# A change to a kernel

A Trainium2 kernel in Tile. Each change is traced through the code before it is run; then its result is given, and at the end why.

## The reference

~~~python
import numpy as np
import jax
import jax.numpy as jnp
def _softmax(x, axis=-1):
    return jax.nn.softmax(x, axis=axis)
def _gelu(x):
    return jax.nn.gelu(x, approximate=True)
def _silu(x):
    return jax.nn.silu(x)
def _sigmoid(x):
    return jax.nn.sigmoid(x)
def _layernorm(x, axis=-1, eps=1e-5):
    m = jnp.mean(x, axis=axis, keepdims=True)
    v = jnp.var(x, axis=axis, keepdims=True)
    return (x - m) / jnp.sqrt(v + eps)
def _scatter_add(tgt, idx, src, axis=0):
    return tgt.at[idx].add(src)
def _segment_sum(src, seg, n):
    return jax.ops.segment_sum(src, seg, n)
kernel_name = 'mk_conv_preact_d2_conv_nchw48_bc757a'
def setup_inputs(seed: int = 0):
    np.random.seed(seed)
    _w = jnp.asarray
    def _rec_inputs():
        import jax
        import jax.numpy as jnp
        _gk = jax.random.key(seed)
        x = -0.0004039 + 1 * jax.random.normal(jax.random.fold_in(_gk, 1), (32, 48, 64, 128), jnp.float32)
        return x
    x = _rec_inputs()
    def _L0_conv_setup():
        import jax, jax.numpy as jnp
        import numpy as np
        B, C, H, W = (32, 48, 64, 128)
        K = 5
        def _conv1d(x, w, b):
            y = jax.lax.conv_general_dilated(x, w, window_strides=(1,), padding=[(2, 2)], dimension_numbers=('NCH', 'OIH', 'NCH'))
            return y + b[None, :, None]
        key = jax.random.key(seed)
        ks = jax.random.split(key, 7)
        s = 0.02
        return {'x': jax.random.normal(ks[0], (B, C, H, W), dtype=jnp.float32), 'down_w': jax.random.normal(ks[1], (C, C, K), dtype=jnp.float32) * s, 'down_b': jax.random.normal(ks[2], (C,), dtype=jnp.float32) * s, 'right_w': jax.random.normal(ks[3], (C, C, K), dtype=jnp.float32) * s, 'right_b': jax.random.normal(ks[4], (C,), dtype=jnp.float32) * s, 'left_w': jax.random.normal(ks[5], (C, C, K), dtype=jnp.float32) * s, 'left_b': jax.random.normal(ks[6], (C,), dtype=jnp.float32) * s}
    _L0_conv_all = _L0_conv_setup()
    _L0_conv_in = {k: v for k, v in _L0_conv_all.items() if k in ('down_w', 'down_b', 'right_w', 'right_b', 'left_w', 'left_b', )}
    del _L0_conv_all
    def _L1_conv_setup():
        import jax, jax.numpy as jnp
        import numpy as np
        B, C, H, W = (32, 48, 64, 128)
        K = 5
        def _conv1d(x, w, b):
            y = jax.lax.conv_general_dilated(x, w, window_strides=(1,), padding=[(2, 2)], dimension_numbers=('NCH', 'OIH', 'NCH'))
            return y + b[None, :, None]
        key = jax.random.key(seed)
        ks = jax.random.split(key, 7)
        s = 0.02
        return {'x': jax.random.normal(ks[0], (B, C, H, W), dtype=jnp.float32), 'down_w': jax.random.normal(ks[1], (C, C, K), dtype=jnp.float32) * s, 'down_b': jax.random.normal(ks[2], (C,), dtype=jnp.float32) * s, 'right_w': jax.random.normal(ks[3], (C, C, K), dtype=jnp.float32) * s, 'right_b': jax.random.normal(ks[4], (C,), dtype=jnp.float32) * s, 'left_w': jax.random.normal(ks[5], (C, C, K), dtype=jnp.float32) * s, 'left_b': jax.random.normal(ks[6], (C,), dtype=jnp.float32) * s}
    _L1_conv_all = _L1_conv_setup()
    _L1_conv_in = {k: v for k, v in _L1_conv_all.items() if k in ('down_w', 'down_b', 'right_w', 'right_b', 'left_w', 'left_b', )}
    del _L1_conv_all
    return {
        "x": x,
        "L0_conv_down_w": _L0_conv_in["down_w"],
        "L0_conv_down_b": _L0_conv_in["down_b"],
        "L0_conv_right_w": _L0_conv_in["right_w"],
        "L0_conv_right_b": _L0_conv_in["right_b"],
        "L0_conv_left_w": _L0_conv_in["left_w"],
        "L0_conv_left_b": _L0_conv_in["left_b"],
        "L1_conv_down_w": _L1_conv_in["down_w"],
        "L1_conv_down_b": _L1_conv_in["down_b"],
        "L1_conv_right_w": _L1_conv_in["right_w"],
        "L1_conv_right_b": _L1_conv_in["right_b"],
        "L1_conv_left_w": _L1_conv_in["left_w"],
        "L1_conv_left_b": _L1_conv_in["left_b"],
    }
def reference(x, L0_conv_down_w, L0_conv_down_b, L0_conv_right_w, L0_conv_right_b, L0_conv_left_w, L0_conv_left_b, L1_conv_down_w, L1_conv_down_b, L1_conv_right_w, L1_conv_right_b, L1_conv_left_w, L1_conv_left_b):
    import jax
    import jax.numpy as jnp
    def _L0_conv_ref(x, down_w, down_b, right_w, right_b, left_w, left_b):
        import jax, jax.numpy as jnp
        import numpy as np
        B, C, H, W = (32, 48, 64, 128)
        K = 5
        def _conv1d(x, w, b):
            y = jax.lax.conv_general_dilated(x, w, window_strides=(1,), padding=[(2, 2)], dimension_numbers=('NCH', 'OIH', 'NCH'))
            return y + b[None, :, None]
        Bb, Cc, Hh, Ww = x.shape
        def step(w, b):
            def f(carry, inp):
                nxt = inp + _conv1d(carry, w, b)
                return (nxt, nxt)
            return f
        xs = jnp.moveaxis(x, 2, 0)
        d0 = xs[0]
        _, d_rest = jax.lax.scan(step(down_w, down_b), d0, xs[1:])
        D = jnp.concatenate([d0[None], d_rest], 0)
        seq = jnp.concatenate([D[Hh - 3::-1], D[Hh - 1:Hh]], 0)
        u0 = D[Hh - 1]
        _, u_rest = jax.lax.scan(step(down_w, down_b), u0, seq)
        U = jnp.concatenate([u0[None], u_rest], 0)[::-1]
        ws = jnp.moveaxis(jnp.moveaxis(U, 0, 2), 3, 0)
        r0 = ws[0]
        _, r_rest = jax.lax.scan(step(right_w, right_b), r0, ws[1:])
        R = jnp.concatenate([r0[None], r_rest], 0)
        l0 = R[Ww - 1]
        _, l_rest = jax.lax.scan(step(left_w, left_b), l0, R[Ww - 2::-1])
        L = jnp.concatenate([l0[None], l_rest], 0)[::-1]
        return jnp.moveaxis(L, 0, 3)
    def _L1_conv_ref(x, down_w, down_b, right_w, right_b, left_w, left_b):
        import jax, jax.numpy as jnp
        import numpy as np
        B, C, H, W = (32, 48, 64, 128)
        K = 5
        def _conv1d(x, w, b):
            y = jax.lax.conv_general_dilated(x, w, window_strides=(1,), padding=[(2, 2)], dimension_numbers=('NCH', 'OIH', 'NCH'))
            return y + b[None, :, None]
        Bb, Cc, Hh, Ww = x.shape
        def step(w, b):
            def f(carry, inp):
                nxt = inp + _conv1d(carry, w, b)
                return (nxt, nxt)
            return f
        xs = jnp.moveaxis(x, 2, 0)
        d0 = xs[0]
        _, d_rest = jax.lax.scan(step(down_w, down_b), d0, xs[1:])
        D = jnp.concatenate([d0[None], d_rest], 0)
        seq = jnp.concatenate([D[Hh - 3::-1], D[Hh - 1:Hh]], 0)
        u0 = D[Hh - 1]
        _, u_rest = jax.lax.scan(step(down_w, down_b), u0, seq)
        U = jnp.concatenate([u0[None], u_rest], 0)[::-1]
        ws = jnp.moveaxis(jnp.moveaxis(U, 0, 2), 3, 0)
        r0 = ws[0]
        _, r_rest = jax.lax.scan(step(right_w, right_b), r0, ws[1:])
        R = jnp.concatenate([r0[None], r_rest], 0)
        l0 = R[Ww - 1]
        _, l_rest = jax.lax.scan(step(left_w, left_b), l0, R[Ww - 2::-1])
        L = jnp.concatenate([l0[None], l_rest], 0)[::-1]
        return jnp.moveaxis(L, 0, 3)
    def _gn(v, G=16, eps=1e-5):
        B_, C_, H_, W_ = v.shape
        g = v.reshape(B_, G, C_ // G, H_, W_)
        m = jnp.mean(g, axis=(2, 3, 4), keepdims=True)
        s = jnp.var(g, axis=(2, 3, 4), keepdims=True)
        return ((g - m) / jnp.sqrt(s + eps)).reshape(v.shape)
    def _ln_c(v, eps=1e-6):
        m = jnp.mean(v, axis=1, keepdims=True)
        s = jnp.var(v, axis=1, keepdims=True)
        return (v - m) / jnp.sqrt(s + eps)
    def _ln_t(v, eps=1e-5):
        m = jnp.mean(v, axis=-1, keepdims=True)
        s = jnp.var(v, axis=-1, keepdims=True)
        return (v - m) / jnp.sqrt(s + eps)
    def _to_tokens(v):
        B_, C_, H_, W_ = v.shape
        return v.reshape(B_, C_, H_ * W_).transpose(0, 2, 1)
    def _from_tokens(t, like):
        B_, C_, H_, W_ = like.shape
        return t.transpose(0, 2, 1).reshape(B_, C_, H_, W_)
    x = x + _L0_conv_ref(_gn(x), L0_conv_down_w, L0_conv_down_b, L0_conv_right_w, L0_conv_right_b, L0_conv_left_w, L0_conv_left_b)
    x = x + _L1_conv_ref(_gn(x), L1_conv_down_w, L1_conv_down_b, L1_conv_right_w, L1_conv_right_b, L1_conv_left_w, L1_conv_left_b)
    return x
~~~

## The kernel

This version passes the check below. Parts that the changes do not touch are left out, as marked.

~~~python
from contextlib import ExitStack
import concourse.bass as bass
import concourse.tile as tile
from concourse import mybir
from concourse._compat import with_exitstack
F32 = mybir.dt.float32
AF = mybir.ActivationFunctionType
ALU = mybir.AluOpType
C = 48
ODD = 64
P = ODD + C
TAPS = 5
GROUPS = 16
GN_EPS = 1e-5
SIDES = (slice(0, C), slice(ODD, ODD + C))
GB = 8
E8 = 8
FULL = 128
NG = E8 * C // FULL
NQ = 4
LOAD = 16
DOWN, RIGHT, LEFT = range(3)
PIECES = (
# ... lines 24 to 34 left out
PRODUCTS = (
# ... lines 36 to 45 left out
BORDER = 2 * C
COLUMNS = {(0, 2, 1): BORDER, (2, 0, -1): BORDER, (0, 1, 0): FULL - C // 3}
# ... lines 48 to 65 left out
WEIGHT_RUNS = weight_runs()
PHASES = (
# ... lines 68 to 80 left out
JOINED = (8, 9)
# ... lines 82 to 90 left out
):
    nc = tc.nc
    B, _, H, W = x.shape
    NK = W // E8
    NH = H // E8
    KQ = NK // NQ
    WQ = W // NQ
    N = NK * GB
    RUN = KQ * GB
    LINE = E8 * RUN
    UNIT = NH * LINE
    SLOT = 2 * NG * UNIT
    HALF = H // 2
    NGRP = B // GB
    BN = 512
    CHANNEL = H * W * GB
    PAD = 1024
    WEIGHTS = NG * NG * FULL
    PR = C * H // FULL
    NBN = PR * W // BN
    assert N == FULL and SLOT == NG * HALF * N and SLOT == 6 * UNIT
    assert GB * PR * W == 2 * SLOT and PR % E8 == 0
    cpool = ctx.enter_context(tc.tile_pool(name="cpool", bufs=1))
    stat_pool = ctx.enter_context(tc.tile_pool(name="stat", bufs=1))
    dram = ctx.enter_context(tc.tile_pool(name="dram", bufs=1, space=bass.MemoryType.DRAM))
    ps_step = ctx.enter_context(
        tc.tile_pool(name="ps_step", bufs=1, space=bass.MemoryType.PSUM)
    )
    ps_rows = ctx.enter_context(
        tc.tile_pool(name="ps_rows", bufs=1, space=bass.MemoryType.PSUM)
    )
    ps_stat = ctx.enter_context(
        tc.tile_pool(name="ps_stat", bufs=1, space=bass.MemoryType.PSUM)
    )
    def const(shape, name):
        return cpool.tile(shape, F32, tag=name, name=name)
# ... lines 127 to 144 left out
    def kept(name):
        return [
            dram.tile([C, CHANNEL + PAD], F32, tag=f"{name}{g}", name=f"{name}{g}")[:, 0:CHANNEL]
            for g in range(NGRP)
        ]
    source = [
        [
            dram.tile([E8 * NQ, C, UNIT], F32, tag=f"xin{g}", name=f"xin{g}")
            if g
            else dram.tile([C, H, NQ, LINE], F32, tag=f"xin{g}", name=f"xin{g}")
            for g in range(NGRP)
        ],
        [
            dram.tile([NQ, NH, E8 * C, LINE], F32, tag=f"mid{g}", name=f"mid{g}")
# ... lines 159 to 162 left out
    taps = [
        [dram.tile([C, TAPS, C], F32, tag=f"taps{i}{j}", name=f"taps{i}{j}") for j in range(3)]
        for i in range(2)
    ]
    spill = [
        dram.tile([2 * NG, FULL, UNIT], F32, tag=f"spill{i}", name=f"spill{i}")
        for i in range(4)
    ]
    HELD = (2, 1, 0)
    held = {
        (j, half): dram.tile([NG, FULL, UNIT], F32, tag=f"held{j}{half}", name=f"held{j}{half}")
# ... lines 174 to 176 left out
    def by_row(t, e, h0, h1, q):
        t = t.rearrange("c (i q a e n) -> e a c i q n", i=E8, q=NQ, a=NH, e=E8)[e, h0 // E8]
        t = t[:, h0 % E8 : h0 % E8 + h1 - h0]
        return t.rearrange("c i q n -> c (i q) n") if q is None else t[:, :, q]
    def x_by_row(t, e, h0, h1):
        t = t.rearrange("(i q) c (a e n) -> e a c i q n", i=E8, a=NH, e=E8)[e, h0 // E8]
        return t[:, h0 % E8 : h0 % E8 + h1 - h0].rearrange("c i q n -> c (i q) n")
    def x_by_col(t, e, j):
        return t[e * NQ + j]
    def natural_row(t, e, h0, h1):
        return t.rearrange("c h q (e n) -> e c (h q) n", e=E8)[e, :, h0 * NQ : h1 * NQ]
    def natural_put(t, r):
        t = t.rearrange("c (a i) q n -> i (c a) (q n)", i=E8)[r % E8]
        return t.rearrange("(p r) n -> r p n", r=PR // E8)[r // E8]
    def natural_col(t, e, j):
        return t.rearrange("c (a i) q n -> i q c a n", i=E8)[e, j]
    def by_quarter(t, e, h0, h1, q):
        t = t[q].rearrange("a (i c) (e n) -> e c (a i) n", i=E8, e=E8)
        return t[e, :, h0:h1]
    def by_unit(t, o, j):
        at = [(o * FULL, 0, FULL)]
        if o == NG - 1:
            at = [(6 * C, 0, 2 * C), (5 * C + C // 3, 2 * C, FULL)]
        t = t[j].rearrange("a m n -> m a n")
        return [(t[r : r + p1 - p0], p0, p1) for r, p0, p1 in at]
    def by_line(t):
        return t.rearrange("p (a n) -> p a n", a=NH)
    def x_put(t, r):
        t = t.rearrange("(i q) c (a n) -> i (c a) q n", i=E8, a=NH)[r % E8]
        return t.rearrange("(p r) q n -> r p q n", r=PR // E8)[r // E8]
    def by_col(t, e, j):
        return t.rearrange("c (i q n) -> i q c n", i=E8, q=NQ)[e, j]
    def dma(dst, src, queue=None):
        (queue or nc.sync).dma_start(dst, src)
# ... lines 211 to 213 left out
    def in_order(fn, *args):
# ... lines 215 to 217 left out
        for ins in traced[n:]:
            if ins.engine in tail:
                tc.add_manual_dep(
# ... lines 221 to 227 left out
            if ins.engine in queues and "DMA" in ins.opcode:
                if fn in together and "queue" in tail:
                    tc.add_manual_dep(
# ... lines 231 to 239 left out
    def pieces(o):
        return [(e, c0, c1, p0) for e, c0, c1, g, p0 in PIECES if g == o]
    coeffs = {}
    def slots(k):
        return (0, 1, 2) if k % 2 == 0 else (2, 1, 0)
    def load_weights(key: str, layer: int, way: int, dma=dma):
        t = taps[layer][way]
        for j in range(TAPS):
            d, si = divmod(TAPS - 1 - j, 2)
            dma(t[:, j], w[SIDES[si], layer, way, d, SIDES[0]])
        nc.gpsimd.memset(wt[key], 0.0)
        for c0, c1, i, p0, at, to, n in WEIGHT_RUNS:
            dma(
                wt[key][p0 : p0 + c1 - c0, i, to : to + n],
                t[c0:c1].rearrange("c k m -> c (k m)")[:, at : at + n],
            )
    def sided(t):
        return t.rearrange("(c s) n -> s c n", s=2)
    def blocks(t, n):
        nc.vector.memset(t, 1.0 / E8)
        for base, step in ((0, 1), (E8 - 1, -1)):
            nc.gpsimd.affine_select(
                t,
                t,
                pattern=[[-step * E8, GROUPS], [0, n]],
                compare_op=ALU.is_ge,
                fill=0.0,
                base=base,
                channel_multiplier=step,
            )
    def load_row_masks():
        for e, c0, c1, o, p0 in PIECES:
            dma(mask_in[p0 : p0 + c1 - c0, o], mask[c0:c1, SIDES[0]])
    def make_masks():
        blocks(mask_x.rearrange("p (g n) -> p g n", g=GROUPS), E8)
        each = mask_in[:, 0]
        blocks(each.rearrange("p (g n) -> p g n", g=GROUPS), C // GROUPS)
        for e, c0, c1, o, p0 in PIECES:
            nc.gpsimd.tensor_copy(maskp[:, o, p0 : p0 + c1 - c0], each[:, c0:c1])
    def spread_row_masks():
        by = C // GROUPS
        for n in range(E8):
            nc.gpsimd.tensor_scalar(
                mask_r.rearrange("p o (g n) -> p n o g", n=E8)[:, n],
                mask_in.rearrange("p o (g n) -> p n o g", n=by)[:, 0],
                2.0 / E8,
                None,
                ALU.mult,
            )
    def stat_tile(shape, name, key):
        return stat_pool.tile(shape, F32, tag=name, name=f"{name}_{key}")
    def scaling(key, layer, g, averages, masks, slack=0):
# ... lines 292 to 295 left out
        def average(ps, *terms):
            for k, rhs in enumerate(terms):
                for i in range(n):
                    nc.tensor.matmul(
                        ps,
                        masks[i],
                        rhs[:, i],
                        start=k == 0 and i == 0,
                        stop=k == len(terms) - 1 and i == n - 1,
                    )
        def expand(ps, *terms):
            for o in range(NG):
                for k, rhs in enumerate(terms):
                    nc.tensor.matmul(
                        ps[:, o], maskp[:, o], rhs, start=k == 0, stop=k == len(terms) - 1
                    )
        def small(name):
            return stat_tile([FULL, NG, GB], name, key)
        ps = ps_stat.tile([FULL, 2 * NG + 2, GB], F32, tag="ps_stat", name=f"ps_{key}")
        average(ps[:, 0], mean_p)
        yield
        scale, offset = (
            stat_pool.tile(
# ... lines 319 to 346 left out
            nc.vector.tensor_tensor(offset, mean, scale, ALU.mult)
            nc.vector.tensor_scalar(offset, offset, -1.0, None, ALU.mult)
            return
        mean_s = small("mean")
        if n > 1:
            mean_c = stat_tile([FULL, GB], "mean_c", key)
            nc.vector.tensor_copy(mean_c, ps[:, 0])
            yield
            expand(mean, mean_c)
            yield
            nc.vector.tensor_tensor(dev, mean_p, mean, ALU.subtract)
            nc.vector.tensor_copy(mean_s, mean)
        else:
            nc.vector.tensor_tensor(dev, mean_p, ps[:, 0:1], ALU.subtract)
        pool.tensor_tensor(dev, dev, dev, ALU.mult)
        if n == 1:
            pool.tensor_tensor(dev, dev, var_p, ALU.add)
        yield
        for _ in range(slack):
            yield
        if n == 1:
            expand(var, dev[:, 0])
        else:
            average(ps[:, 1 + NG], dev, var_p)
            yield
            var_c = stat_tile([FULL, GB], "var_c", key)
            nc.vector.tensor_copy(var_c, ps[:, 1 + NG])
            yield
            expand(var, var_c)
        yield
        var_s = small("var")
        nc.vector.tensor_scalar(var_s, var, GN_EPS, None, ALU.add)
        std = small("std")
        nc.scalar.activation(std, var_s, AF.Sqrt)
        if n == 1:
            expand(mean, mean_p[:, 0])
        yield
        if n == 1:
            nc.vector.tensor_copy(mean_s, mean)
        yield
        for _ in range(slack):
            yield
        r0 = std
        nc.vector.reciprocal(r0, std)
        t0 = spare
        pool.tensor_tensor(t0, var_s, r0, ALU.mult)
        pool.tensor_tensor(t0, t0, r0, ALU.mult)
        yield
        pool.tensor_scalar(t0, t0, -0.5, 1.5, ALU.mult, ALU.add)
        pool.tensor_tensor(scale, r0, t0, ALU.mult)
        pool.tensor_tensor(offset, mean_s, scale, ALU.mult)
        pool.tensor_scalar(offset, offset, -1.0, None, ALU.mult)
    class InputStats:
        def __init__(self, key, nv):
            self.nv = nv
            self.mv = stat_tile([FULL, 1, GB, 2], "mv_x", key)
            if nv:
                self.st = stat_tile([FULL, nv, NBN * 6], "bn", key)
            if nv < GB:
                self.sum, self.neg, self.dev2 = (
                    stat_tile([FULL, GB, NBN], f"{n}_x", key)[:, nv:] for n in ("sum", "neg", "dev2")
                )
        def take(self, i, nat, b):
            for n in range(nat.shape[-1] // BN):
                at = slice(6 * (i + n), 6 * (i + n + 1))
                nc.vector.bn_stats(self.st[:, b, at], nat[:, b, n * BN : (n + 1) * BN])
        def aggregate(self, b):
            nc.vector.bn_aggr(self.mv[:, 0, b], self.st[:, b])
        def take_others(self, i, nat):
            k = nat.shape[-1] // BN
            for square in (False, True):
                for b in range(self.nv, GB):
                    for n in range(k):
                        at = b - self.nv, slice(i + n, i + n + 1)
                        piece = nat[:, b, n * BN : (n + 1) * BN]
                        if square:
                            nc.scalar.activation(
                                junk,
                                piece,
                                AF.Square,
                                bias=self.neg[:, at[0], at[1]],
                                accum_out=self.dev2[:, at[0], at[1]],
                            )
                        else:
                            nc.scalar.activation(
                                junk,
                                piece,
                                AF.Identity,
                                accum_out=self.sum[:, at[0], at[1]],
                            )
                if not square:
                    at = slice(i, i + k)
                    nc.scalar.mul(self.neg[:, :, at], self.sum[:, :, at], -1.0 / BN)
        def __call__(self, key, slack):
            mv = self.mv
            pool = nc.gpsimd if slack else nc.vector
            yield
            if self.nv < GB:
                n = GB - self.nv
                mean = stat_tile([FULL, GB], "mean_x", key)[:, 0:n]
                nc.vector.tensor_reduce(mean, self.sum, mybir.AxisListType.X, ALU.add)
                nc.vector.tensor_scalar(mean, mean, 1.0 / (NBN * BN), None, ALU.mult)
                nc.vector.tensor_copy(mv[:, 0, self.nv :, 0], mean)
                yield
                dev = self.neg
                pool.tensor_tensor(
                    dev, dev, mean.unsqueeze(2).to_broadcast([FULL, n, NBN]), ALU.add
                )
                pool.tensor_tensor(dev, dev, dev, ALU.mult)
                yield
                pool.tensor_scalar(self.dev2, self.dev2, 1.0 / BN, None, ALU.mult)
                pool.tensor_tensor(dev, dev, self.dev2, ALU.add)
                for _ in range(slack):
                    yield
                var = stat_tile([FULL, GB], "var_x", key)[:, 0:n]
                nc.vector.tensor_reduce(var, dev, mybir.AxisListType.X, ALU.add)
                nc.vector.tensor_scalar(mv[:, 0, self.nv :, 1], var, 1.0 / NBN, None, ALU.mult)
                yield
            self.result = mv[:, :, :, 0], mv[:, :, :, 1]
    class ResultStatsV:
        def __init__(self, key):
            self.st = stat_tile([FULL, NG * GB, NQ * 6], "bn", key)
        def take(self, j, g, nat, b):
            view = nat.rearrange("p (n b) -> p b n", b=GB)
            nc.vector.bn_stats(self.st[:, g * GB + b, 6 * j : 6 * (j + 1)], view[:, b])
        def __call__(self, key, slack):
            mv = stat_tile([FULL, NG, GB, 2], "mv_r", key)
            for g in range(NG):
                for b in range(GB):
                    nc.vector.bn_aggr(mv[:, g, b], self.st[:, g * GB + b])
                yield
            self.result = mv[:, :, :, 0], mv[:, :, :, 1]
    class ResultStatsA:
        def __init__(self, key):
            self.sum, self.neg, self.dev2 = (
                stat_tile([FULL, NG * GB, NQ], n, key) for n in ("sum", "neg", "dev2")
            )
        def take(self, j, g, nat):
            n = UNIT // GB
            view = nat.rearrange("p (n b) -> p b n", b=GB)
            at = slice(g * GB, (g + 1) * GB)
            for b in range(GB):
                i = g * GB + b
                nc.scalar.activation(
                    junk[:, 0:n], view[:, b], AF.Identity, accum_out=self.sum[:, i, j : j + 1]
                )
            nc.scalar.mul(self.neg[:, at, j], self.sum[:, at, j], -1.0 / n)
            for b in range(GB):
                i = g * GB + b
                nc.scalar.activation(
                    junk[:, 0:n],
                    view[:, b],
                    AF.Square,
                    bias=self.neg[:, i, j : j + 1],
                    accum_out=self.dev2[:, i, j : j + 1],
                )
        def __call__(self, key, slack):
            n = UNIT // GB
            pool = nc.gpsimd if slack else nc.vector
            mean = stat_tile([FULL, NG * GB], "mean_r", key)
            nc.vector.tensor_reduce(mean, self.sum, mybir.AxisListType.X, ALU.add)
            nc.vector.tensor_scalar(mean, mean, 1.0 / (NQ * n), None, ALU.mult)
            yield
            dev = self.neg
            pool.tensor_tensor(
                dev, dev, mean.unsqueeze(2).to_broadcast([FULL, NG * GB, NQ]), ALU.add
            )
            pool.tensor_tensor(dev, dev, dev, ALU.mult)
            yield
            pool.tensor_scalar(self.dev2, self.dev2, 1.0 / n, None, ALU.mult)
            pool.tensor_tensor(dev, dev, self.dev2, ALU.add)
            for _ in range(slack):
                yield
            var = stat_tile([FULL, NG * GB], "var_r", key)
            nc.vector.tensor_reduce(var, dev, mybir.AxisListType.X, ALU.add)
            nc.vector.tensor_scalar(var, var, 1.0 / NQ, None, ALU.mult)
# ... lines 523 to 526 left out
    def flat(b):
        return x[b].rearrange("c h w -> (c h w)").rearrange("(p m) -> p m", p=FULL)
    def take_in(g, r0, nat):
        n = nat.shape[-1] // W
        src = x[g * GB : (g + 1) * GB].rearrange("b c h w -> b (c h w)")
        src = src.rearrange("b (p m) -> p b m", p=FULL)
        dma(nat, src[:, :, r0 * W : (r0 + n) * W])
    def permute(nat, r0, perm, engines):
        rows = perm.shape[-1] // (W * GB)
        src = nat.rearrange("p b (r q k e) -> p r q e k b", q=NQ, k=KQ, e=E8)
        dst = perm.rearrange("p (r q e k b) -> p r q e k b", r=rows, q=NQ, e=E8, b=GB)
        for i in range(rows * NQ):
            r, q = divmod(i, NQ)
            eng = engines[i * len(engines) // (rows * NQ)]
            copy = eng.copy if eng is nc.scalar else eng.tensor_copy
            copy(dst[:, r, q], src[:, r0 + r, q])
    def put_out(g, r, perm):
        n = perm.shape[-1] // (W * GB)
        for i in range(n):
            one = perm[:, i * W * GB : (i + 1) * W * GB]
            if g:
                dma(x_put(source[0][g], r + i), one.rearrange("p (q n) -> p q n", q=NQ))
            else:
                dma(natural_put(source[0][g], r + i), one)
    def row_views(k):
        return [slot[i].rearrange("p (o h n) -> p o h n", o=NG, h=HALF) for i in slots(k)]
    def place(k, h):
        first = k
        while first in JOINED:
            first -= 1
        since = k - first
        turned = (since + 1) // 2 % 2 if h < HALF else since % 2
        c = h % HALF // E8
        return HALF // E8 - 1 - c if turned else c
    def rows_at(k, h0, h1):
        places = sorted(place(k, h) for h in range(h0, h1, E8))
        at = places[0] * E8 + h0 % E8
        assert h0 // HALF == (h1 - 1) // HALF and places[-1] - places[0] == len(places) - 1
        return row_views(k)[h0 // HALF][:, :, at : at + h1 - h0]
    def row(k, h):
        return rows_at(k, h, h + 1)[:, :, 0]
# ... lines 568 to 603 left out
    def scale_rows(k, h0, h1, groups=range(NG)):
        _, layer, g = PHASES[k]
        scale, offset = coeffs[layer, g]
        view = rows_at(k, h0, h1).rearrange("p o h (k b) -> p o b (h k)", b=GB)
        for o in groups:
            for b in range(GB):
                args = view[:, o, b], scale[:, o, b : b + 1], offset[:, o, b : b + 1]
                nc.scalar.activation(
                    args[0], args[0], AF.Identity, bias=args[2], scale=args[1]
                )
    def scale_at_once(k, h0, h1, eng, o0=0, o1=NG):
        _, layer, g = PHASES[k]
        view = rows_at(k, h0, h1)[:, o0:o1]
        view = view.rearrange("p o h (k b) -> p o (h k) b", b=GB)
        for t, op in zip(coeffs[layer, g], (ALU.mult, ALU.add)):
            t = t[:, o0:o1].unsqueeze(2).to_broadcast([FULL, o1 - o0, (h1 - h0) * NK, GB])
            eng.tensor_tensor(view, view, t, op)
    UNITS = [(g, half) for g in range(NG) for half in range(2)]
    def quarter(k, j):
        return slot[slots(k)[j % 3]].rearrange("p (o s n) -> p s o n", s=2, o=NG)
    def load_unit(k, j, i, a0=0, a1=NH, e0=0, e1=E8, queue=None):
        _, layer, pair = PHASES[k]
        o, half = UNITS[i]
        part = slice(a0 * LINE, a1 * LINE)
        for e, c0, c1, p0 in pieces(o):
            if not e0 <= e < e1:
                continue
            dma(
                quarter(k, j)[p0 : p0 + c1 - c0, half, o, part],
                by_col(ups[layer][2 * pair + half], e, j)[c0:c1, part],
                queue,
            )
    turns = [0]
    def send_row(k, h, wanted):
        here = row(k - 1, h)
        for e, c0, c1, o, p0 in PIECES:
            if e not in wanted:
                continue
            for i, d0, d1, to, q0 in PIECES:
                a, b = max(c0, d0), min(c1, d1)
                if i != h or a >= b:
                    continue
                turns[0] += 1
                dma(
                    quarter(k, 0)[q0 + a - d0 : q0 + b - d0, 1, to, e * RUN : (e + 1) * RUN],
                    here[p0 + a - c0 : p0 + b - c0, o, 0:RUN],
                    nc.scalar if turns[0] % 2 else nc.sync,
                )
    def send_rest(k, wanted):
        for e in wanted:
            for h in range(E8 - 1, -1, -1):
                send_row(k, h, (e,))
    together += [send_row, send_rest]
    def hold_queue(k):
        nc.scalar.copy(junk[:, BN - 1 :], quarter(k, 0)[:, 0, 0, RUN : RUN + 1])
    def spill_unit(k, i, back):
        _, layer, pair = PHASES[k]
        o, half = UNITS[i]
        here, there = quarter(k, 0)[:, half, o], spill[2 * layer + pair][i]
        if back:
            dma(here, there)
        else:
            dma(there, here)
# ... lines 667 to 680 left out
    def add_residual(k, j, i, nat, eng=nc.gpsimd):
        o, half = UNITS[i]
        unit = quarter(k, j)[:, half, o]
        eng.tensor_tensor(unit, unit, nat, ALU.add)
    def keep_result(k, j, i):
        _, layer, pair = PHASES[k]
        o, half = UNITS[i]
        for there, p0, p1 in by_unit(source[1][2 * pair + half], o, j):
            dma(there, by_line(quarter(k, j)[:, half, o])[p0:p1])
    def by_image(t):
        return t.rearrange("p (a e k b) -> p a b k e", a=NH, e=E8, b=GB)
    def by_w(t):
        return t.rearrange("p (a b k e) -> p a b k e", a=NH, b=GB, e=E8)
    def permute_unit(k, j, i, perm, engines):
        o, half = UNITS[i]
        src = by_image(quarter(k, j)[:, half, o])
        for a in range(NH):
            eng = engines[a % len(engines)]
            copy = eng.copy if eng is nc.scalar else eng.tensor_copy
            copy(by_w(perm)[:, a], src[:, a])
    def in_output(j, g, e):
        t = out[g * GB : (g + 1) * GB].rearrange("b c (a e) w -> e (c a) b w", e=E8)
        return t[e, :, :, j * WQ : (j + 1) * WQ]
    def store_result(k, j, i, perm):
        pair = PHASES[k][2]
        o, half = UNITS[i]
        for n, (e, c0, c1, p0) in enumerate(pieces(o)):
            dst = in_output(j, 2 * pair + half, e)[c0 * NH : c1 * NH]
            src = perm[p0 : p0 + c1 - c0].rearrange("p (a b n) -> p a b n", a=NH, b=GB)
            queue = nc.scalar if n % 2 and k == len(PHASES) - 1 else nc.sync
            dma(dst.rearrange("(c a) b n -> c a b n", a=NH), src, queue)
    def hold_result(j, i, perm):
        o, half = UNITS[i]
        dma(held[j, half][o], perm, nc.scalar)
    def let_result(j, half, e):
        src = held[j, half].rearrange("o p (a b n) -> (o p a) b n", a=NH, b=GB)
        for n, c0, c1, g, p0 in PIECES:
            if n == e:
                at = (g * FULL + p0) * NH
                dma(in_output(j, half, e)[c0 * NH : c1 * NH], src[at : at + (c1 - c0) * NH])
    def step(key, weights, b_at, src, inp, dst, whole, part, turn=lambda t: t):
        ps = [
            ps_step.tile([FULL, 2 * N], F32, tag=f"step{o}", name=f"step{o}_{key}")
            for o in range(NG)
        ]
        left = [sum(1 for p in PRODUCTS if p[1] == o) for o in range(NG)]
        seen = [0] * NG
        for i, o, s in PRODUCTS:
# ... lines 729 to 750 left out
        def part(t, s):
            return t[:, max(0, s) * GB : N + min(0, s) * GB]
# ... lines 753 to 762 left out
    def beside(a, b):
        shift = b.offset - a.offset
        assert a.ap == b.ap and shift > 0
        return bass.AP(a.tensor, a.offset, [a.ap[0], (shift, 2), *a.ap[1:]])
    def lines(t):
        return t.rearrange("p (m b) -> p m b", b=GB)
# ... lines 769 to 771 left out
        def both(u, d, o):
            u, d = lines(u[:, o]), lines(d[:, o])
            return beside(*((u, d) if first else (d, u)))
        def inp(o):
            if hu:
                return both(row(ku, hu - 1), row(kd, hd), o)
            pair = lines(last.rearrange("p (o n) -> p o n", o=NG)[:, o]), lines(row(kd, hd)[:, o])
            return pair if first else pair[::-1]
        def part(t, s):
            return t[:, max(0, s) : NK + min(0, s)]
# ... lines 782 to 794 left out
        def col(v):
            kb, e = divmod(v, E8)
            j, kk = divmod(kb, KQ)
            view = slot[slots(k)[j % 3]].rearrange(
                "p (o m e k b) -> p o e k m b", o=NG, e=E8, k=KQ, b=GB
            )
            return lambda o: view[:, o, e, kk]
        def part(t, s):
            t = t.rearrange("p (s a) b -> p s a b", s=2)
            return t[:, :, max(0, s) : NH + min(0, s)] if s else t
        step(
            f"{layer}{pair}{'drl'[way]}{v1}",
            wt["right" if way == RIGHT else "left"],
            (layer, way),
            col(v0),
            col(v1),
            col(v1),
            lambda ps: ps[:, 0:N].rearrange("p (m b) -> p m b", b=GB),
            part,
        )
    def scans(k):
        if PHASES[k][0] == "rows":
            if k not in JOINED:
                for h in range(1, H):
                    yield 1, lambda h=h: row_step(k, h, row(k, h - 1), row(k, h), "d")
            end = last.rearrange("p (o n) -> p o n", o=NG)
            for h in range(H - 2, -1, -1):
                if k + 1 in JOINED:
                    yield 2, lambda h=h: two_row_step(k, h, k + 1, H - 1 - h)
                else:
                    yield 1, lambda h=h: row_step(
                        k, h, row(k, h + 1), row(k, h - 1) if h else end, "u"
                    )
        else:
            for v in range(1, W):
                yield 1, lambda v=v: col_step(k, RIGHT, v - 1, v)
            for v in range(W - 2, -1, -1):
                yield 1, lambda v=v: col_step(k, LEFT, v + 1, v)
    agenda = []
    def at(t, fn, *args):
        agenda.append((t, len(agenda), fn, args))
    def spread(t, gen, every):
        def go(t):
            if next(gen, "end") != "end":
                at(t + every, go, t + every)
                agenda.sort(key=lambda a: a[:2])
        at(t, go, t)
    def plan_input(g, times, work, lag, nats, perms):
        stats = InputStats(f"x{g}", 0)
        rows = nats[0].shape[-1] // W
        ahead, pieces_of = len(nats), rows * W // BN
        per = rows * W * GB // perms[0].shape[-1]
        for j, t in enumerate(times):
            nat = nats[j % ahead]
            if g > 1:
                at(t - 7, take_in, g, rows * j, nat)
            for i in range(per):
                perm, r = perms[i % len(perms)], i * rows // per
                at(t + i * work / per, permute, nat, r, perm, [nc.gpsimd])
                at(t + i * work / per + 4, put_out, g, rows * j + r, perm)
            at(t + lag, stats.take_others, pieces_of * j, nat)
            if g == 1 and j + ahead < len(times):
                at(t + 7, take_in, g, rows * (j + ahead), nat)
        t += work + lag + (0, 2, 2, 5)[g]
        spread(t, scaling(f"x{g}", 0, g, stats, x_masks, (0, 0, 8, 0)[g]), 1)
    def plan_rows(k, t0, prev):
        down, up = (2 if k in JOINED else 1), (2 if k + 1 in JOINED else 1)
        t_up = t0 + down * (H - 1)
        if k == 1:
            ahead, scaled = (-34, -18, -3, 12), (-12, -2, 17, 33)
        elif prev == "cols":
            ahead, scaled = (-28, -12, 4, 20), (-13, 3, 19, 35)
        else:
            ahead, scaled = (-54, -43, 0, 11), (-22, -8, 16, 30)
            if not PHASES[k][1]:
                ahead = (-46, -32, 0, 11)
        if k in JOINED:
            for i in range(H // E8):
                h, t = i * E8, t0 + 2 * i * E8
                for o in range(NG):
                    at(t - 34 + 2 * o, take_rows, k, h, h + E8, o)
                at(t - 17, scale_rows, k, h, h + E8)
        elif k:
            for i in range(4):
                if PHASES[k][1]:
                    for o in range(NG):
                        t = t0 + ahead[i] - 2 + 3 * o
                        at(t, take_rows, k, i * LOAD, (i + 1) * LOAD, o)
                else:
                    at(t0 + ahead[i], move_rows, k, i * LOAD, (i + 1) * LOAD, False)
                at(t0 + scaled[i], scale_rows, k, i * LOAD, (i + 1) * LOAD)
        cuts = list(range(0, H + 1, E8))
        following = PHASES[k + 1][0] == "cols"
        seam = following and follows(k + 1)
        if seam:
            cuts = cuts[2:]
            end = t_up + up * (H - 1)
            at(end - E8, move_rows, k, E8, 2 * E8, True, 0)
            for h in range(E8 - 1, -1, -1):
                at(end - h, send_row, k + 1, h, range(0, E8 // 2))
            at(end, send_rest, k + 1, range(E8 // 2, E8))
            for q in range(1, NQ):
                at(end + 0.1 if q == 1 else end + 1.6, move_rows, k, 0, 2 * E8, True, q)
        for h0, h1 in zip(cuts, cuts[1:]):
            t = t_up + up * (H - 1 - h0)
            if k == 0:
                t += 16 if h0 >= HALF else 68
            elif up == 2:
                t += 1
            elif not following:
                t = t_up + 29 + 5 * (H - h1) / E8 + (34 if h1 <= HALF else 0)
            at(t, move_rows, k, h0, h1, True)
        at(
            t_up,
            nc.gpsimd.tensor_copy,
            last.rearrange("p (o n) -> p o n", o=NG),
            row(k, H - 1),
        )
    def follows(k):
        _, layer, pair = PHASES[k]
        return PHASES[k - 1] == ("rows", layer, 2 * pair + 1)
    def plan_cols(k, t0, prev):
        _, layer, pair = PHASES[k]
        n = 2 * NG
        after = prev == "cols"
        if follows(k):
            at(t0 + 1.2, hold_queue, k)
        for i in range(n):
            if follows(k) and UNITS[i][1] == 1:
                other = nc.gpsimd
                at(t0 - 31 + i, load_unit, k, 0, i, 4, NH, 0, E8, other)
# ... lines 926 to 965 left out
                    at(max(direct[u - n][0] + 3, t - 21), load_residual, k, j, i, nat)
                at(t, add_residual, k, j, i, nat)
                at(t + 4, keep_result, k, j, i)
                unit = quarter(k, j)[:, half, o]
                if half == 0:
                    for b in range(GB):
                        at(t + 5 + b, stats[0].take, j, o, unit, b)
                else:
                    at(t + 1, stats[1].take, j, o, unit)
            else:
                at(t, add_residual, k, j, i, nat)
                at(t + 2.5, permute_unit, k, j, i, nat, (nc.gpsimd, nc.scalar, nc.scalar))
                if final or j not in HELD:
                    at(t + 4.5, store_result, k, j, i, nat)
                else:
                    at(t + 4.5, hold_result, j, i, nat)
                if final and j == 1:
                    at(t + 4.7, load_residual, k, 0, i, last_tiles(k)[i])
                if u >= 2 and u - 2 + n < len(direct):
                    at(t + 4.6, load_residual, k, *direct[u - 2 + n][1:], tiles[(u - 2) % n])
        if layer == 0:
            t = units[-1][0] + (14 if pair else 70)
            g = 2 * pair
            spread(t, scaling(f"r{g}", 1, g, stats[0], r_masks, 8), 1)
            spread(t + 20, scaling(f"r{g + 1}", 1, g + 1, stats[1], r_masks, 8), 1)
        if layer:
            at(left + 10, nc.scalar.copy, junk[:, BN - 1 :], quarter(k, 3)[:, 0, 0, RUN - 1 : RUN])
        if layer and not final:
            todo = [(j, half, e) for j in HELD for half in range(2) for e in range(E8)]
            for n, what in enumerate(todo):
                at(end + 63 + 1.9 * n, let_result, *what)
        if final:
            at(end + 4, last_results, k)
    def last_tiles(k):
        s = slot[slots(k)[2]].rearrange("p (i n) -> p i n", i=2 * NG)
        return [s[:, i] for i in range(2 * NG)]
    def last_results(k):
        for i, nat in enumerate(last_tiles(k)):
            perm = (*(stage[:, n] for n in range(4)), *spare_tiles)[i]
            add_residual(k, 0, i, nat, nc.vector)
            permute_unit(k, 0, i, perm, (nc.scalar, nc.gpsimd, nc.vector))
            store_result(k, 0, i, perm)
    starts, end = [], 0
    for k, (kind, *_) in enumerate(PHASES):
        n = (H if kind == "rows" else W) - 1
        starts.append(end - 2 * n if k in JOINED else end)
        end = starts[-1] + (2 if k in JOINED else 1) * n + (2 if k + 1 in JOINED else 1) * n
    for k, (kind, layer, _) in enumerate(PHASES):
        (plan_rows if kind == "rows" else plan_cols)(k, starts[k], PHASES[k - 1][0])
    def wide_nat(i0, n):
        return arena[:, i0 : i0 + GB * n * W].rearrange("p (b m) -> p b m", b=GB)
    tiles = [stage[:, i] for i in range(4)]
    nats1 = [wide_nat(2 * SLOT + i * UNIT * 2, 4) for i in range(4)]
    plan_input(1, [starts[0] + 44 + 7.5 * j for j in range(6)], 5, 1, nats1, tiles[2:4])
    nats = [wide_nat(3 * SLOT, 4)]
    times = [starts[1] + 28 + 16 * j for j in range(3)]
    times += [starts[2] + 60 + 13 * j for j in range(3)]
    plan_input(2, times, 6, 6, nats, tiles[2:4])
    times = [starts[2] + 106 + 13 * j for j in range(3)]
    times += [starts[3] + 42 + 13 * j for j in range(3)]
    plan_input(3, times, 6, 6, nats, tiles[2:4])
    def more_weights(key, layer, way):
        load_weights(key, layer, way)
    at(starts[1] + 20, load_row_masks)
    at(starts[1] + 40, spread_row_masks)
    at(starts[1] + 50, more_weights, "right", 0, RIGHT)
    at(starts[1] + 54, more_weights, "left", 0, LEFT)
    at(starts[3] + 50, more_weights, "down1", 1, DOWN)
    at(starts[6] + 50, more_weights, "right", 1, RIGHT)
    at(starts[6] + 54, more_weights, "left", 1, LEFT)
    def first_group():
        def aside(dst, src):
            dma(dst, src, nc.scalar)
        shift = wt["left"].rearrange("p i n -> p (i n)")
        start = 7 * C // 3
        span = 2 * FULL + start - C // 3 - ODD
        SETS = ((0, C), (ODD, ODD + C))
        def selects(piece, s=0):
            e, c0, c1, o, p0 = piece
            at = s * (span + FULL)
            at += span if c0 and p0 else start - p0 + c0
            return shift[:, at : at + FULL]
        rows = PR // 2
        four = E8 // 2
        n = W * GB
        parts = [wide_nat(SLOT + i * SLOT, rows) for i in range(2)]
        top = wide_nat(3 * SLOT, four)
        turned = stage[:, 2:4].rearrange("p i n -> p (i n)").rearrange("p (r n) -> p r n", n=n)
        stats = InputStats("x0", GB)
        free = WEIGHTS + 2 * n
        zeros = early[:, free : free + NG * FULL + 6]
        free += NG * FULL + 6
        kernel = early[:, free : free + TAPS * C + 6]
        def load_kernel():
            nc.vector.memset(kernel, 0.0)
            nc.vector.memset(zeros, 0.0)
            for j in range(TAPS):
                d, si = divmod(TAPS - 1 - j, 2)
                to = kernel[0:C, j * C : (j + 1) * C]
                dma(to, w[SIDES[si], 0, DOWN, d, SIDES[0]], nc.scalar if j % 2 else nc.sync)
            dma(kernel[0:C, TAPS * C :], bias[0:C].rearrange("c l k -> c (l k)"), nc.scalar)
        def make_ident():
            nc.vector.memset(shift[:, 0 : 2 * (span + FULL)], 0.0)
            for s, (p0, p1) in enumerate(SETS):
                at = s * (span + FULL)
                whole, part = shift[:, at : at + span], shift[:, at + span : at + span + FULL]
                for t, base in ((whole, start), (part, 2 * C - C // 3)):
                    nc.gpsimd.affine_select(
                        t,
                        t,
                        pattern=[[1, t.shape[-1]]],
                        compare_op=ALU.not_equal,
                        fill=1.0,
                        base=p0 - base,
                        channel_multiplier=-1,
# ... lines 1081 to 1095 left out
        def place_kernel(i):
            ps = ps_rows.tile([FULL, BN], F32, tag=f"rows{i}", name=f"rows{i}")
# ... lines 1098 to 1124 left out
        def put_rows(*engines):
            for eng in engines:
                r, perm = order[put[0]], tiles[put[0]]
                put[0] += 1
                permute(parts[r // rows], r % rows, perm, (eng,))
                put_out(0, r, perm)
        def rows_by_product(s, o):
            ps = ps_rows.tile([FULL, four * N], F32, tag=f"rows{o}", name=f"rows{o}_{s}")
# ... lines 1133 to 1147 left out
        def scale_shared(h0, h1):
            scale_rows(0, h0, h1, range(1))
            for o in range(1, NG):
                scale_at_once(0, h0, h1, pool, o, o + 1)
# ... lines 1152 to 1178 left out
        for b in range(GB):
            stats.take(NBN // 2, parts[1], b)
            stats.aggregate(b)
        put_rows(act, pool, act)
# ... lines 1183 to 1205 left out
    agenda.sort(key=lambda a: a[:2])
    done = 0
    def catch_up(t):
        while agenda and agenda[0][0] <= t:
            _, _, fn, args = agenda.pop(0)
            in_order(fn, *args)
# ... lines 1212 to 1217 left out
_WAYS = ("down", "right", "left")
# ... lines 1219 to 1233 left out
def _group_mask(np):
    group = np.full(P, -1)
    for s in SIDES:
        group[s] = np.arange(C) // (C // GROUPS)
    same = (group[:, None] == group[None, :]) & (group[:, None] >= 0)
    return np.where(same, np.float32(GROUPS / (2 * C)), np.float32(0))
def kernel(**inputs):
# ... lines 1241 to 1247 left out
    args = [
        nc.dram_tensor(name, a.shape, mybir.dt.from_np(a.dtype), kind="ExternalInput").ap()
        for name, a in arrays.items()
    ]
    args.append(nc.dram_tensor("out_0", x.shape, F32, kind="ExternalOutput").ap())
# ... lines 1253 to 1257 left out
~~~

## The check

Each version is built for the chip and then run in the instruction-level simulator with its race detector on. The run must end, and the outputs must be finite and agree with the reference within bounds. A version can fail by a data race, a semaphore race, a deadlock, NaN or inf, wrong values, a read of memory that it has not written, or a refusal by the build. The simulator fills memory that was never written with NaN and refuses most reads of bytes that still belong to an earlier tile. Tile gives a tile its slot at its first write; tiles of one tag take their slots in the order in which the code first writes them, while other ready work may be reordered; a deadlock over slots is found when the kernel is built.

## Change 1, to the kernel above

~~~diff
--- before.py
+++ after.py
@@ -399,12 +399,14 @@
     class InputStats:
         def __init__(self, key, nv):
             self.nv = nv
+            odd = int(key[1:]) % 2
+            turns = ("sum_x", f"neg_x{odd}", f"dev2_x{odd}")
             self.mv = stat_tile([FULL, 1, GB, 2], "mv_x", key)
             if nv:
                 self.st = stat_tile([FULL, nv, NBN * 6], "bn", key)
             if nv < GB:
                 self.sum, self.neg, self.dev2 = (
-                    stat_tile([FULL, GB, NBN], f"{n}_x", key)[:, nv:] for n in ("sum", "neg", "dev2")
+                    stat_tile([FULL, GB, NBN], n, key)[:, nv:] for n in turns
                 )
         def take(self, i, nat, b):
             for n in range(nat.shape[-1] // BN):
@@ -855,7 +857,7 @@
             at(t + lag, stats.take_others, pieces_of * j, nat)
             if g == 1 and j + ahead < len(times):
                 at(t + 7, take_in, g, rows * (j + ahead), nat)
-        t += work + lag + (0, 2, 2, 5)[g]
+        t += work + lag + (0, 2, 2, 1)[g]
         spread(t, scaling(f"x{g}", 0, g, stats, x_masks, (0, 0, 8, 0)[g]), 1)
     def plan_rows(k, t0, prev):
         down, up = (2 if k in JOINED else 1), (2 if k + 1 in JOINED else 1)
@@ -867,7 +869,7 @@
         else:
             ahead, scaled = (-54, -43, 0, 11), (-22, -8, 16, 30)
             if not PHASES[k][1]:
-                ahead = (-46, -32, 0, 11)
+                ahead, scaled = (-42, -30, 0, 11), (-16, -4, 16, 30)
         if k in JOINED:
             for i in range(H // E8):
                 h, t = i * E8, t0 + 2 * i * E8
@@ -1018,11 +1020,11 @@
     nats1 = [wide_nat(2 * SLOT + i * UNIT * 2, 4) for i in range(4)]
     plan_input(1, [starts[0] + 44 + 7.5 * j for j in range(6)], 5, 1, nats1, tiles[2:4])
     nats = [wide_nat(3 * SLOT, 4)]
-    times = [starts[1] + 28 + 16 * j for j in range(3)]
-    times += [starts[2] + 60 + 13 * j for j in range(3)]
+    times = [starts[1] + 28 + 16 * j for j in range(2)]
+    times += [starts[2] + 60 + 13 * j for j in range(4)]
     plan_input(2, times, 6, 6, nats, tiles[2:4])
-    times = [starts[2] + 106 + 13 * j for j in range(3)]
-    times += [starts[3] + 42 + 13 * j for j in range(3)]
+    times = [starts[2] + 112 + 13 * j for j in range(2)]
+    times += [starts[3] + 42 + 13 * j for j in range(4)]
     plan_input(3, times, 6, 6, nats, tiles[2:4])
     def more_weights(key, layer, way):
         load_weights(key, layer, way)
~~~

### Trace

1. The diff, hunk by hunk.
 - `InputStats.__init__`: adds `odd` and `turns`. The `stat` pool tags change from `sum_x`, `neg_x`, `dev2_x` to `sum_x`, `neg_x0`/`neg_x1`, `dev2_x0`/`dev2_x1`. Shapes stay `[FULL, GB, NBN]`.
 - `plan_input`: the start of the group 3 scaling moves from +5 to +1.
 - `plan_rows`: for layer 0 rows after rows with k other than 1, `ahead` goes from (-46, -32, 0, 11) to (-42, -30, 0, 11), and `scaled` from (-22, -8, 16, 30) to (-16, -4, 16, 30). This touches `slot` and the DRAM `source` tiles.
 - `times` of groups 2 and 3: 3+3 chunks become 2+4, and the first time of group 3 moves from `starts[2] + 106` to `starts[2] + 112`. This touches the shared `nats`, `tiles[2:4]`, `source[0][2]` and `source[0][3]`.

2. New names. Keys are "x0" to "x3", so `int(key[1:]) % 2` gives 0, 1, 0, 1. For x0, `nv` is GB = 8, so nothing is made under `turns`. x1 and x3 get `neg_x1` and `dev2_x1`; x2 gets `neg_x0` and `dev2_x0`. In `take_others`, `accum_out=self.sum` writes sum, `nc.scalar.mul(self.neg...)` writes neg, and the Square writes dev2, each before `__call__` reads it. Growth: PR = 48*64/128 = 24 and NBN = 24*128/512 = 6, so a tile is 8*6*4 = 192 bytes per partition. Two more make 384 bytes plus padding. The growth is small and the total is not printed.

3. Start values. `starts` uses n = 63 for rows and 127 for columns, twice each when nothing is joined. x2 still runs in `starts[2]`, so phase 2 is not group 2's rows. x3 runs in `starts[3]`, so phase 3 is not group 3's rows. `follows` and the weight loads at `starts[1] + 50` fit rows 0, rows 1, columns 0, rows 2, rows 3, columns 1. The edited branch, `if not PHASES[k][1]` under prev = rows and k other than 1, is therefore phase 4, group 3. That gives starts of 0, 126, 252, 506, 632, so `starts[4] = starts[3] + 126`.

4. Can the single slot of `sum_x` deadlock between x2 and x3? x2's last chunk is at starts[2]+60+39 = +99, with `take_others` at +105. Its scaling begins at 99+6+6+2 = +113. The printed `__call__` yields once and then reduces `self.sum` at about +114. x3's first write to sum is at 112+6 = +118. Unless the left-out opening of `scaling` adds four or more yields, the read is traced first. x2's neg and dev2 live on through slack 8 to about +125, which overlaps x3's Square at +118; separate tags cover that overlap.

5. Is the shared `nats[0]` overwritten early? x2's last `take_others` at +105 ties with x3's first `take_in` at 112-7 = +105. The sort is by `a[:2]`, and group 2's entries have lower indices, so the reads are traced before the load. Within a group, chunk j's `take_others` at t+6 ties with the next `take_in` at t+13-7 = t+6, and again the lower index goes first. Both accesses are to one buffer, so Tile adds the wait.

6. Group 3's new chunk times are starts[2]+112, starts[2]+125, and starts[3]+42, +55, +68, +81. Each nat has rows = 4. UNIT = 8*256 = 2048, so `per` = 4*128*8/2048 = 2. Permutes run at t and t+3, and `put_out` at t+4 and t+7. First chunk: r = 0,1 and 2,3. Middle chunk j = 3 (+55): r = 12 to 15 at +59 and +62. Last chunk j = 5 (+81): r = 20,21 at +85 and r = 22,23 at +88.

7. Is `source[0][3]` complete before phase 4 reads it? The first read is `at(t0 + ahead[i], move_rows, k, i * LOAD, (i + 1) * LOAD, False)` with i = 0. That is starts[4]-42 = starts[3]+84, for rows 0 to 15. The last puts are at +85 and +88, so two puts are traced after the load. In the passing code the last chunk was at +68, with puts at +72 and +75, and the load was at 126-46 = +80, five units of margin. The change moves the chunk by 13 and the load by only 4.

8. Do rows 0 to 15 need those late puts? `take_in` maps partition p, row r to flat row 24p + r of (c h). For p = 2, r = 20 the flat row is 68, which is c = 1, h = 4. For p = 2, r = 22 it is 70, which is c = 1, h = 6. `x_put` writes `t, r` into index i = r % 8 = 4 to 7 and group r // 8 = 2, over all partitions. `x_by_row` for h0 // E8 = 0 takes i = 0 to 7 and every channel, so c = 1, h = 4 is read. Those bytes have no writer before +85.

9. Can the trace order rescue it? `agenda.sort` orders by time, and `catch_up` pops an entry with `agenda[0][0] <= t` in list order, so +84 is traced before +85. Tile takes dependencies from the traced order: the later put becomes a write after the read, and the load waits for nothing from it. This is an ordered early read rather than a race. The tile is tagged `xin3` and allocated once, so no earlier tile owns these bytes; they were simply never written. `move_rows` is partly left out, and the printed helpers offer only `x_by_row` on `source[0]` for a group above 0. `x` itself is not in the blocked layout.

10. What does the load carry? Never-written bytes hold NaN. The DMA reads that NaN on its way to `slot`. If the load went through, `scale_rows` at starts[4]-16 = starts[3]+110 would then apply Identity with scale and bias to rows 0 to 15, which keeps NaN, and the down scan would spread it through the matmuls.

11. Remaining places. x3's scaling begins at 81+6+6+1 = +94. Printed yields are four in `__call__` and six in `scaling`, so the last writes come at about +104, before `scale_rows` at +110; unseen yields could use up the margin of six. The `r0` scaling of columns 0 shares tags such as "std" and `ps_stat`. Its start rests on `units`, which is left out, so an overlap with x3 stays open. x2's source is complete at starts[2]+106, while phase 3 loads at starts[3]-28 = starts[2]+226, which is ample.

12. Weighing. The read at starts[3]+84 before the puts at +85 and +88 is fixed by the traced order on every schedule. It reads unwritten DRAM for the scan of group 3. The open overlap of steps 4 and 11 is only possible. Memory that was never written shows as NaN, so the forecast is NaN on the way; a report naming the unwritten read itself is the nearest alternative.

Verdict before the run: it produces NaN or inf (chance of passing: 6 in 100).

### Result

The version produced NaN or inf.

~~~text
NonfiniteError: xin3_82 has 8192 nan elements, 16.666666666666664%
~~~

## Trying a fix

Steps 6 to 9 found it: xin3_82 is group 3's `source[0][3]`, and the 16.67% NaN is 4 of 24 rows per partition, r = 20 to 23. Those 8192 of 49152 elements are the puts at +85 and +88, so the load must be traced after +88.

~~~diff
--- before.py
+++ after.py
@@ -870,5 +870,5 @@
             ahead, scaled = (-54, -43, 0, 11), (-22, -8, 16, 30)
             if not PHASES[k][1]:
-                ahead, scaled = (-42, -30, 0, 11), (-16, -4, 16, 30)
+                ahead, scaled = (-37, -30, 0, 11), (-16, -4, 16, 30)
         if k in JOINED:
             for i in range(H // E8):
~~~

The first load moves to `starts[3]` + 89, after both puts, so Tile sees writes before the read; -38 would tie with +88 and sort the load first. The second load, at +96, and `scale_rows`, at +110, keep their order. No space is added, and chunk and scaling times stay, so the order of statistics that built is kept. Left-out yields in `scaling` could still put the coefficients after +110. Chance of passing: 86 in 100.

The patched version passed the check.

The run confirms that the load at +89, one unit after the last put, ends the fault; the patched version was not run on a chip. It cures the fault and keeps the 2+4 split, giving up five units of lead before `scale_rows`. "Those 8192 of 49152 elements are the puts" is false: the two `put_out` calls write 4*128*1024 = 524288 elements, of which 8192 fall in this slice. The new tags were not tested alone.

## Why change 1 failed

The rule comes from the code: `agenda.sort` and `catch_up` fix the traced order, and Tile derives its waits from that order, so a load waits for no put traced after it. Before the change the last puts stood at +75 and the load at +80, so every row was written first.

A chip would be harmed (not run): the load would take whatever the DRAM held.

The trace in hindsight. The forecast was right, for the right cause. Steps 6 and 7 decided it, and step 8 showed that rows 0 to 15 need the missing rows. Recounted, one claim in step 4 is false: the last read of `self.dev2` stands before the slack loop, at about +116 by the printed yields, so only `neg` lives through the slack and overlaps x3's writes at +118; the forecast does not rest on it. Two claims in step 9 are false as well: the body of `move_rows` is left out whole, not partly, and `x_by_row` is not the only printed view for such a tile, since `x_by_col` fits its layout too. The 49152 elements in the message, 48*32*32, are the size of one `x_by_row` slice of eight rows, so the forecast stands. The message stops at `xin3`, so the spread through `scale_rows` and the scan in step 10 was not run. Step 3 inferred the order of the left-out `PHASES`; the runs fit it. Steps 4 and 11 left doubts about shared stat tags, resting on left-out parts of `scaling` and `plan_cols`. The patched version keeps those lines and the first `scaled` value, -16, and passes, so in the simulator they do no damage.

To carry over. When a schedule of timed entries moves a producer's chunk or a consumer's read, compare the time of each write with the first read of the rows that it fills, and settle equal times by the order of the entries: a traced-later write never holds back an earlier read.
